# Column norms and row floors on GpSimd for the first similarity graph: one power instead of two, with a separate ready signal for the floors

A Trainium2 kernel in raw Bass, reviewed for correctness before it was run.

## The reference

~~~python
import numpy as np
import jax
import jax.numpy as jnp
def _softmax(x, axis=-1):
    return jax.nn.softmax(x, axis=axis)
def _gelu(x):
    return jax.nn.gelu(x, approximate=True)
def _silu(x):
    return jax.nn.silu(x)
def _sigmoid(x):
    return jax.nn.sigmoid(x)
def _layernorm(x, axis=-1, eps=1e-05):
    m = jnp.mean(x, axis=axis, keepdims=True)
    v = jnp.var(x, axis=axis, keepdims=True)
    return (x - m) / jnp.sqrt(v + eps)
def _scatter_add(tgt, idx, src, axis=0):
    return tgt.at[idx].add(src)
def _segment_sum(src, seg, n):
    return jax.ops.segment_sum(src, seg, n)
kernel_name = 'mk_adj_resnorm_d2_adj_r2_678535'
def setup_inputs(seed: int=0):
    np.random.seed(seed)
    _w = jnp.asarray
    def _rec_inputs():
        import jax
        import jax.numpy as jnp
        _gk = jax.random.key(seed)
        x = -9.229e-05 + 0.9999 * jax.random.normal(jax.random.fold_in(_gk, 1), (128, 64, 512), jnp.float32)
        _a = jax.random.bernoulli(jax.random.fold_in(_gk, 2), 0.0625, (64, 64))
        _a = jnp.logical_or(_a, jnp.swapaxes(_a, -1, -2))
        _a = jnp.logical_or(_a, jnp.eye(64, dtype=bool))
        _af = _a.astype(jnp.float32)
        adj = _af
        return (x, adj)
    x, adj = _rec_inputs()
    def _L0_gnn_setup():
        import jax, jax.numpy as jnp
        import numpy as np
        DIM = 199
        K_HOP = 3
        def _khop_support(n, k):
            A = np.eye(n, dtype=np.float64)
            idx = np.arange(n)
            A[idx, (idx + 1) % n] = 1.0
            A[(idx + 1) % n, idx] = 1.0
            S = np.linalg.matrix_power(A, k)
            return (S > 0).astype(np.float32)
        key = jax.random.key(seed)
        kx, kk = jax.random.split(key)
        batch, n, f = (128, DIM, 512)
        x = jax.random.normal(kx, (batch, n, f), dtype=jnp.float32)
        support = jnp.asarray(_khop_support(n, K_HOP))
        limit = float(np.sqrt(6.0 / (n + n)))
        kernel = jax.random.uniform(kk, (n, n), minval=-limit, maxval=limit, dtype=jnp.float32)
        bias = jnp.zeros((f,), dtype=jnp.float32)
        return {'x': x, 'support': support, 'kernel': kernel, 'bias': bias}
    _L0_gnn_all = _L0_gnn_setup()
    _L0_gnn_in = {k: v for k, v in _L0_gnn_all.items() if k in ('bias',)}
    del _L0_gnn_all
    def _L1_gnn_setup():
        import jax, jax.numpy as jnp
        import numpy as np
        EPS = 1e-08
        def _row_stochastic_causal(A, causal_mask):
            A = A * causal_mask
            deg = jnp.maximum(A.sum(axis=-1, keepdims=True), EPS)
            return A / deg
        key = jax.random.key(seed)
        k = jax.random.split(key, 5)
        B, N, D = (4, 1024, 512)
        s = 1.0 / np.sqrt(D)
        h = jax.random.normal(k[0], (B, N, D), dtype=jnp.float32)
        W_lang = jax.random.normal(k[1], (D, D), dtype=jnp.float32) * s
        W_grav = jax.random.normal(k[2], (D, D), dtype=jnp.float32) * s
        W_V = jax.random.normal(k[3], (D, D), dtype=jnp.float32) * s
        W_O = jax.random.normal(k[4], (D, D), dtype=jnp.float32) * s
        causal_mask = jnp.tril(jnp.ones((N, N), dtype=jnp.float32))
        gate_logit = jnp.zeros((), jnp.float32)
        log_sigma = jnp.zeros((), jnp.float32)
        return {'h': h, 'causal_mask': causal_mask, 'W_lang': W_lang, 'W_grav': W_grav, 'W_V': W_V, 'W_O': W_O, 'gate_logit': gate_logit, 'log_sigma': log_sigma}
    _L1_gnn_all = _L1_gnn_setup()
    _L1_gnn_in = {k: v for k, v in _L1_gnn_all.items() if k in ('W_lang', 'W_grav', 'W_V', 'W_O', 'gate_logit', 'log_sigma')}
    del _L1_gnn_all
    return {'x': x, 'adj': adj, 'L0_gnn_bias': _L0_gnn_in['bias'], 'L1_gnn_W_lang': _L1_gnn_in['W_lang'], 'L1_gnn_W_grav': _L1_gnn_in['W_grav'], 'L1_gnn_W_V': _L1_gnn_in['W_V'], 'L1_gnn_W_O': _L1_gnn_in['W_O'], 'L1_gnn_gate_logit': _L1_gnn_in['gate_logit'], 'L1_gnn_log_sigma': _L1_gnn_in['log_sigma']}
def reference(x, adj, L0_gnn_bias, L1_gnn_W_lang, L1_gnn_W_grav, L1_gnn_W_V, L1_gnn_W_O, L1_gnn_gate_logit, L1_gnn_log_sigma):
    import jax
    import jax.numpy as jnp
    def _L0_gnn_ref(x, support, kernel, bias):
        import jax, jax.numpy as jnp
        import numpy as np
        DIM = 199
        K_HOP = 3
        def _khop_support(n, k):
            A = np.eye(n, dtype=np.float64)
            idx = np.arange(n)
            A[idx, (idx + 1) % n] = 1.0
            A[(idx + 1) % n, idx] = 1.0
            S = np.linalg.matrix_power(A, k)
            return (S > 0).astype(np.float32)
        W = support * kernel
        out = jnp.einsum('bnf,nm->bmf', x, W)
        out = out + bias
        return out
    def _L1_gnn_ref(h, causal_mask, W_lang, W_grav, W_V, W_O, gate_logit, log_sigma):
        import jax, jax.numpy as jnp
        import numpy as np
        EPS = 1e-08
        def _row_stochastic_causal(A, causal_mask):
            A = A * causal_mask
            deg = jnp.maximum(A.sum(axis=-1, keepdims=True), EPS)
            return A / deg
        z_l = jnp.einsum('bnd,ed->bne', h, W_lang)
        z_g = jnp.einsum('bnd,ed->bne', h, W_grav)
        v = jnp.einsum('bnd,ed->bne', h, W_V)
        N = h.shape[-2]
        not_eye = 1.0 - jnp.eye(N, dtype=h.dtype)
        zn = z_l / jnp.maximum(jnp.linalg.norm(z_l, axis=-1, keepdims=True), EPS)
        A_l = jnp.maximum(jnp.einsum('bnd,bmd->bnm', zn, zn), 0.0) * not_eye
        sq = jnp.sum(z_g * z_g, axis=-1, keepdims=True)
        d2 = jnp.maximum(sq + jnp.swapaxes(sq, -1, -2) - 2.0 * jnp.einsum('bnd,bmd->bnm', z_g, z_g), 0.0)
        sigma = jnp.exp(log_sigma)
        A_g = jnp.exp(-d2 / (2.0 * sigma * sigma)) * not_eye
        K_l = _row_stochastic_causal(A_l, causal_mask)
        K_g = _row_stochastic_causal(A_g, causal_mask)
        w_l = jax.nn.sigmoid(gate_logit)
        K = w_l * K_l + (1.0 - w_l) * K_g
        out = jnp.einsum('bnm,bmd->bnd', K, v)
        return jnp.einsum('bnd,ed->bne', out, W_O)
    x = _layernorm(x + _L0_gnn_ref(x, adj, adj, L0_gnn_bias), axis=-1)
    x = _layernorm(x + _L1_gnn_ref(x, adj, L1_gnn_W_lang, L1_gnn_W_grav, L1_gnn_W_V, L1_gnn_W_O, L1_gnn_gate_logit, L1_gnn_log_sigma), axis=-1)
    return x
_drawn_inputs = setup_inputs
def setup_inputs(seed=0):
    import zlib
    import numpy as np
    out = dict(_drawn_inputs(seed))
    spreads = {'L0_gnn_bias': (0.0, 0.1)}
    factors = {}
    for name, (base, spread) in spreads.items():
        noise = np.random.default_rng([zlib.crc32(name.encode()), seed]).standard_normal(out[name].shape)
        drawn = base * np.exp(spread * noise) if base else spread * noise
        out[name] = jnp.asarray(drawn.astype(out[name].dtype))
    for name, factor in factors.items():
        out[name] = (out[name] * factor).astype(out[name].dtype)
    return out
~~~

## The kernel before

This version passed the check below.

Parts that the change does not touch are left out, as marked.

~~~python
import concourse.bass as bass
from concourse import mybir
from contextlib import ExitStack
def bass_two_layer_graph_resnorm(
    nc: bass.Bass,
    x: bass.AP,
    adj: bass.AP,
    bias: bass.AP,
    w_lang: bass.AP,
    w_grav: bass.AP,
    w_v: bass.AP,
    w_o: bass.AP,
    gate_logit: bass.AP,
    log_sigma: bass.AP,
    out: bass.AP,
):
    fp32 = mybir.dt.float32
    fp32r = mybir.dt.float32r
    ALU = mybir.AluOpType
    ACT = mybir.ActivationFunctionType
    B, N, D = x.shape
    R = 128
    NP = 4
    NG = B * N // (R * NP)
    DC = D // R
    GT = NP * R
    LN_EPS = 1e-5
    EPS = 1e-8
    L, G = 0, 1
    NBLK = DC * (DC + 1) // 2
    ROW_AT = [i * DC - i * (i - 1) // 2 for i in range(DC)]
    PROJ = [(L, 3), (L, 0), (L, 2), (L, 1), (G, 3), (G, 0), (G, 2), (G, 1)] + [("u", p) for p in range(NP)]
    NPROJ = len(PROJ)
    WARM_UP = 27
    NRING = 3
    NSETUP = 2 * DC + 2 * DC
    assert NG % 2 == 0 and NPROJ % NRING == 0
    def ring_of(k):
        return (NSETUP + k) % NRING
    x_v = x.rearrange("(g p b) n f -> g (b n) p f", p=NP, b=2)
    out_v = out.rearrange("(g p b) n f -> g (b n) p f", p=NP, b=2)
    ctx = ExitStack()
    with ctx:
        def sb(name, shape, dt=fp32):
            return ctx.enter_context(nc.sbuf_tensor(name, shape, dt))
        def pb(name):
            return ctx.enter_context(nc.psum_tensor(name, [R, 512], fp32))
        def sem(name):
            return ctx.enter_context(nc.semaphore(name))
        ident = sb("ident", [R, R])
        off_diag = sb("off_diag", [R, R])
        adj_bd = sb("adj_bd", [R, R])
        mask = sb("mask", [R, R])
        mix = sb("mix", [R, R])
        mix_hi = sb("mix_hi", [R, R], fp32r)
        mix_lo = sb("mix_lo", [R, R], fp32r)
        bias_bc = sb("bias_bc", [R, D])
        gates = sb("gates", [R, 2])
        gate_e = sb("gate_e", [R, 2])
        gate_t = sb("gate_t", [R, 4])
        inv_2s2 = sb("inv_2s2", [R, 1])
        mixw = sb("mixw", [R, 4])
        pow_half = sb("pow_half", [R, 4])
        T_hi = [sb(f"T_hi{s}", [R, NBLK, R], fp32r) for s in (L, G)]
        T_lo = [sb(f"T_lo{s}", [R, NBLK, R], fp32r) for s in (L, G)]
        M_hi = sb("M_hi", [R, DC, D], fp32r)
        M_lo = sb("M_lo", [R, DC, D], fp32r)
        x_sb = sb("x_sb", [R, NP, D])
        x_hi = sb("x_hi", [R, NP, D], fp32r)
        x_lo = sb("x_lo", [R, NP, D], fp32r)
        h_sb = [sb(f"h_sb{i}", [R, NP, D]) for i in range(2)]
        hT_hi = [sb(f"hT_hi{i}", [R, DC, GT], fp32r) for i in range(2)]
        hT_lo = [sb(f"hT_lo{i}", [R, DC, GT], fp32r) for i in range(2)]
        yT_hi = sb("yT_hi", [R, DC, 2, GT], fp32r)
        yT_lo = sb("yT_lo", [R, DC, 2, GT], fp32r)
        u_hi = sb("u_hi", [R, NP, D], fp32r)
        u_lo = sb("u_lo", [R, NP, D], fp32r)
        P_sb = [sb(f"P_sb{q}", [R, 2, 2, R]) for q in range(2)]
        diag_scr = sb("diag_scr", [R, 4, R])
        S2 = sb("S2", [R, 2, 2, R])
        X0 = sb("X0", [R, 2, R])
        X_l = sb("X_l", [R, 2, R])
        E_g = sb("E_g", [R, 2, R])
        X_g = sb("X_g", [R, 2, R])
        K_l = sb("K_l", [R, 2, R])
        K_sb = sb("K_sb", [R, 2, R])
        KT_hi = [sb(f"KT_hi{q}", [R, 2, R], fp32r) for q in range(2)]
        KT_lo = [sb(f"KT_lo{q}", [R, 2, R], fp32r) for q in range(2)]
        sq = [sb(f"sq{q}", [R, 2, 2]) for q in range(2)]
        sq_floor = [sb(f"sq_floor{q}", [R, 2, 2]) for q in range(2)]
        norms = [sb(f"norms{q}", [R, 2, 2]) for q in range(2)]
        floors = [sb(f"floors{q}", [R, 4]) for q in range(2)]
        sums = sb("sums", [R, 4])
        dens = sb("dens", [R, 4])
        recs = sb("recs", [R, 4])
        coef = sb("coef", [R, 4])
        y_bn = sb("y_bn", [R, NP, 6])
        y_mv = sb("y_mv", [R, NP, 2])
        y_ve = sb("y_ve", [R, NP])
        y_nm = sb("y_nm", [R, NP])
        y_rs = sb("y_rs", [R, NP])
        y_nb = sb("y_nb", [R, NP])
        z_bn = sb("z_bn", [R, NP, 6])
        z_mv = sb("z_mv", [R, NP, 2])
        z_ve = sb("z_ve", [R, NP])
        z_nm = sb("z_nm", [R, NP])
        z_rs = sb("z_rs", [R, NP])
        z_nb = sb("z_nb", [R, NP])
        o_sb = sb("o_sb", [R, NP, D])
        w_raw = [sb("w_raw", [R, DC, D]), o_sb, h_sb[1]]
        yT_w = [t[:, :, :, :].rearrange("p a s t -> p (a s t)") for t in (yT_hi, yT_lo)]
        def half(view, k):
            return view[:, k * DC * D:(k + 1) * DC * D].rearrange("p (c d) -> p c d", c=DC)
        W_hi = [half(yT_w[0], 0), half(yT_w[0], 1), u_hi[:, :, :], hT_hi[1][:, :, :]]
        W_lo = [half(yT_w[1], 0), half(yT_w[1], 1), u_lo[:, :, :], hT_lo[1][:, :, :]]
        ring = [pb(f"ring{i}") for i in range(NRING)]
        bank_x = pb("bank_x")
        bank_k = pb("bank_k")
        bank_p = pb("bank_p")
        bank_pt = pb("bank_pt")
        bank_r = pb("bank_r")
        hT_banks = [bank_x, bank_k, bank_pt, bank_r]
        p_ps = bank_p[:, :].rearrange("r (p s c) -> r p s c", p=2, s=2)
        last_p_ps = bank_x[:, :].rearrange("r (p s c) -> r p s c", p=2, s=2)
        pt_ps = bank_pt[:, :].rearrange("r (p s c) -> r p s c", p=2, s=2)
        row_ps = bank_r[:, 0:2 * R].rearrange("r (p c) -> r p c", p=2)
        kt_ps = bank_pt[:, 0:2 * R].rearrange("r (p c) -> r p c", p=2)
        w_loaded = [sem(f"w_loaded{i}") for i in range(4)]
        adj_zeroed = sem("adj_zeroed")
        adj_loaded = sem("adj_loaded")
        bias_loaded = sem("bias_loaded")
        gates_loaded = sem("gates_loaded")
        ident_ready = sem("ident_ready")
        pow_ready = sem("pow_ready")
        mix_steps = sem("mix_steps")
        gate_exp = sem("gate_exp")
        gate_steps = sem("gate_steps")
        w_hi_done = sem("w_hi_done")
        w_lo_done = sem("w_lo_done")
        setup_done = sem("setup_done")
        setup_hi = sem("setup_hi")
        setup_split = sem("setup_split")
        x0_loaded = [sem(f"x0_loaded{c}") for c in range(2)]
        x_loaded = sem("x_loaded")
        x0_hi_done = sem("x0_hi_done")
        x_hi_done = sem("x_hi_done")
        x_lo_done = sem("x_lo_done")
        l0_done = sem("l0_done")
        y_added = sem("y_added")
        y_counted = sem("y_counted")
        y_stats = sem("y_stats")
        y_ve_done = sem("y_ve_done")
        y_rs_done = sem("y_rs_done")
        y_scale = sem("y_scale")
        h_ready = sem("h_ready")
        hT_done = sem("hT_done")
        hT_hi_done = sem("hT_hi_done")
        hT_split = sem("hT_split")
        proj_done = sem("proj_done")
        proj_hi = sem("proj_hi")
        proj_split = sem("proj_split")
        gram_done = sem("gram_done")
        p_copied = sem("p_copied")
        sq_done = sem("sq_done")
        floor_done = sem("floor_done")
        norm_done = sem("norm_done")
        shift_done = sem("shift_done")
        cols_ready = sem("cols_ready")
        pt_done = sem("pt_done")
        rows_done = sem("rows_done")
        s2_done = sem("s2_done")
        x0_done = sem("x0_done")
        xl_done = sem("xl_done")
        exp_done = sem("exp_done")
        xg_done = sem("xg_done")
        dens_done = sem("dens_done")
        recs_done = sem("recs_done")
        coef_done = sem("coef_done")
        kl_done = sem("kl_done")
        k_done = sem("k_done")
        kt_done = sem("kt_done")
        kt_hi_done = sem("kt_hi_done")
        kt_split = sem("kt_split")
        ku_done = sem("ku_done")
        z_added = sem("z_added")
        z_counted = sem("z_counted")
        z_stats = sem("z_stats")
        z_ve_done = sem("z_ve_done")
        z_rs_done = sem("z_rs_done")
        z_scale = sem("z_scale")
        o_ready = sem("o_ready")
        o_last_ready = sem("o_last_ready")
        stored = [sem(f"stored{p}") for p in range(NP)]
        block = ctx.enter_context(nc.Block())
        def p_bank(g, q):
            return last_p_ps if isinstance(g, int) and g == NG - 1 and q else p_ps
        def parts(hi, lo, hi2, lo2):
            return [(hi, hi2), (hi, lo2), (lo, hi2)]
        def settle(engine):
            engine.nop(nofuse=True)
        @block.sync
        def _(sp):
            sp.dma_start(x_sb[:, 0:2, :], x_v[0][:, 0:2, :]).then_inc(x0_loaded[0], 16)
            sp.wait_ge(adj_zeroed, 1)
            for b in range(2):
                s = slice(b * N, (b + 1) * N)
                sp.dma_start(adj_bd[s, s], adj).then_inc(adj_loaded, 16)
            sp.dma_start(w_raw[0][:, :, :], w_lang.rearrange("(c p) d -> p c d", p=R)).then_inc(w_loaded[0], 16)
            sp.dma_start(bias_bc[:, :], bias.partition_broadcast(R)).then_inc(bias_loaded, 16)
            sp.dma_start(x_sb[:, 2:4, :], x_v[0][:, 2:4, :]).then_inc(x0_loaded[1], 16)
            sp.dma_start(gates[:, 0:1], gate_logit.partition_broadcast(R)).then_inc(gates_loaded, 16)
            sp.dma_start(gates[:, 1:2], log_sigma.partition_broadcast(R)).then_inc(gates_loaded, 16)
            for i, w in ((1, w_grav), (2, w_v)):
                sp.dma_start(w_raw[i][:, :, :], w.rearrange("(c p) d -> p c d", p=R)).then_inc(w_loaded[i], 16)
            sp.wait_ge(w_lo_done, DC)
            sp.dma_start(w_raw[0][:, :, :], w_o.rearrange("(c p) d -> p c d", p=R)).then_inc(w_loaded[3], 16)
            sp.wait_ge(x_lo_done, NP)
            sp.dma_start(x_sb[:, :, :], x_v[1]).then_inc(x_loaded, 16)
            def load(g):
                sp.wait_ge(x_lo_done, NP * g)
# ... lines 221 to 238 left out
        def _(pe):
# ... lines 240 to 249 left out
            def transpose_h(g, par, p):
# ... lines 251 to 256 left out
                    pe.wait_ge(kt_split, 2 * g - 2)
                else:
                    pe.wait_ge(z_added, NP * g - NP)
                for c in range(DC):
                    last = pe.transpose(hT_banks[p][:, c * R:(c + 1) * R], h_sb[par][:, p, c * R:(c + 1) * R], ident[:, :])
                last.then_inc(hT_done, 1)
            def project(g, par, k):
                kind, j = PROJ[k]
                if k == 0:
                    pe.wait_ge(hT_split, NP * g + NP)
                if isinstance(g, int) and g == 0 and k < NRING:
                    pe.wait_ge(setup_split, NSETUP - NRING + 1 + k)
                else:
                    pe.wait_ge(proj_split, NPROJ * g + k - NRING + 1)
                bank = ring[ring_of(k)]
                if kind == "u":
                    s = slice(j * R, (j + 1) * R)
                    terms = [(a[:, i, s], b[:, i, :]) for i in range(DC)
                             for a, b in parts(hT_hi[par], hT_lo[par], M_hi, M_lo)]
                else:
                    terms = [(a[:, ROW_AT[i] + j - i, :], b[:, i, :]) for i in range(j + 1)
                             for a, b in parts(T_hi[kind], T_lo[kind], hT_hi[par], hT_lo[par])]
                for n, (a, b) in enumerate(terms):
                    last = pe.matmul(bank[:, :], a, b, start=n == 0, stop=n == len(terms) - 1)
                last.then_inc(proj_done, 1)
            def gram(g, par, q):
                pe.wait_ge(proj_split, NPROJ * g + 2 * DC)
                if isinstance(g, int) and g == NG - 1:
                    if not q:
                        pe.wait_ge(p_copied, 2 * g)
                elif q:
                    pe.wait_ge(p_copied, 2 * g + q)
                else:
                    pe.wait_ge(y_added, NP * g + 2 * NP)
                for pp in range(2):
                    s = slice((2 * q + pp) * R, (2 * q + pp + 1) * R)
                    terms = [(a[:, i, s], b[:, i, :, s]) for i in range(DC)
                             for a, b in parts(hT_hi[par], hT_lo[par], yT_hi, yT_lo)]
                    for n, (a, b) in enumerate(terms):
                        last = pe.matmul(p_bank(g, q)[:, pp, :, :], a, b, start=n == 0, stop=n == len(terms) - 1)
                last.then_inc(gram_done, 1)
            def transpose_p(g, q):
                d = 2 * g + q
                pe.wait_ge(shift_done, d + 1)
                if q:
                    pe.wait_ge(s2_done, d)
                for pp in range(2):
                    for s in (L, G):
                        last = pe.transpose(pt_ps[:, pp, s, :], P_sb[q][:, pp, s, :], ident[:, :])
                last.then_inc(pt_done, 1)
                pe.wait_ge(cols_ready, d + 1)
                if q:
                    pe.wait_ge(x0_done, d)
                for pp in range(2):
                    last = pe.transpose(row_ps[:, pp, :], norms[q][:, 1, pp:pp + 1].to_broadcast([R, R]), ident[:, :])
                last.then_inc(rows_done, 1)
            def transpose_k(g, q):
                pe.wait_ge(k_done, 2 * g + q + 1)
                pe.wait_ge(s2_done, 2 * g + 2)
                if q:
                    pe.wait_ge(kt_split, 2 * g + 1)
                for pp in range(2):
                    last = pe.transpose(kt_ps[:, pp, :], K_sb[:, pp, :], ident[:, :])
                last.then_inc(kt_done, 1)
            def apply_k(g, p):
                pe.wait_ge(kt_split, 2 * g + p // 2 + 1)
                pe.wait_ge(proj_split, NPROJ * g + 2 * DC + p + 1)
                if p == 1:
                    pe.wait_ge(x0_done, 2 * g + 2)
                elif p >= 2:
                    pe.wait_ge(z_added, NP * g + p - 1)
                bank = (bank_k, bank_r)[p % 2]
                for n, (a, b) in enumerate(parts(KT_hi[p // 2], KT_lo[p // 2], u_hi, u_lo)):
                    last = pe.matmul(bank[:, :], a[:, p % 2, :], b[:, p, :], start=n == 0, stop=n == 2)
                last.then_inc(ku_done, 1)
            def step(g, par, tail=True):
                project(g, par, 0)
                if tail:
                    transpose_p(g - 1, 0)
                project(g, par, 1)
                project(g, par, 2)
                project(g, par, 3)
                if tail:
                    transpose_p(g - 1, 1)
                project(g, par, 4)
                if tail:
                    transpose_k(g - 1, 0)
                project(g, par, 5)
                project(g, par, 6)
                if tail:
                    apply_k(g - 1, 0)
                    apply_k(g - 1, 1)
                project(g, par, 7)
                if tail:
                    transpose_k(g - 1, 1)
                layer0(g + 1, 0)
                layer0(g + 1, 1)
                project(g, par, 8)
                if tail:
                    apply_k(g - 1, 2)
                    apply_k(g - 1, 3)
                layer0(g + 1, 2)
                layer0(g + 1, 3)
                project(g, par, 9)
                project(g, par, 10)
                gram(g, par, 0)
                transpose_h(g + 1, 1 - par, 0)
                transpose_h(g + 1, 1 - par, 1)
                project(g, par, 11)
# ... lines 366 to 368 left out
            at = 0
            def setup(cols, terms, split_by=None, split_before=0):
                nonlocal at
                if at >= NRING:
                    pe.wait_ge(setup_split, at - NRING + 1)
                for n, (a, b) in enumerate(terms):
                    if split_by is not None and n % 3 == 0:
                        pe.wait_ge(split_by, split_before + n // 3 + 1)
                    last = pe.matmul(ring[at % NRING][:, 0:cols], a, b, start=n == 0, stop=n == len(terms) - 1)
# ... lines 378 to 380 left out
            for _ in range(WARM_UP):
                pe.transpose(bank_r[:, 0:R], ident[:, :], ident[:, :])
            pe.wait_ge(mix_steps, 5)
            for s in (L, G):
                layer0(0, 2 * s)
                layer0(0, 2 * s + 1)
                for i in range(DC):
                    setup(D - i * R, [(a[:, e, i * R:(i + 1) * R], b[:, e, i * R:D]) for e in range(DC)
                                      for a, b in parts(W_hi[s], W_lo[s], W_hi[s], W_lo[s])],
                          w_lo_done if i == 0 else None, DC * s)
            pe.wait_ge(w_loaded[3], 16)
            for e in range(DC):
# ... lines 393 to 395 left out
                for f in range(DC):
                    last = pe.transpose(ring[at % NRING][:, f * R:(f + 1) * R],
                                        w_raw[0][:, f, e * R:(e + 1) * R], ident[:, :])
                last.then_inc(setup_done, 1)
                at += 1
# ... lines 401 to 403 left out
            for i in range(DC):
                setup(D, [(a[:, e, i * R:(i + 1) * R], b[:, e, :]) for e in range(DC)
                          for a, b in parts(W_hi[2], W_lo[2], W_hi[3], W_lo[3])],
                      setup_split if i == 0 else None, 2 * DC)
            step(0, 0, tail=False)
            step(1, 1)
# ... lines 410 to 452 left out
        def _(act):
# ... lines 454 to 484 left out
            def scale_l(g, q):
                act.wait_ge(coef_done, 2 * g + q + 1)
                for pp in range(2):
                    last = act.activation(K_l[:, pp, :], X_l[:, pp, :], ACT.Copy, scale=coef[:, pp:pp + 1])
                last.then_inc(kl_done, 1)
            def hi_kt(g, q):
# ... lines 491 to 616 left out
        def _(dve):
            def add_y(g, par, q):
# ... lines 619 to 625 left out
                    dve.bn_stats(y_bn[:, p, :], h_sb[par][:, p, :]).then_inc(y_counted, 1)
                dve.wait_ge(y_counted, NP * g + 2 * q + 2)
                settle(dve)
                for p in duo:
                    last = dve.bn_aggr(y_mv[:, p, :], y_bn[:, p, :])
                last.then_inc(y_stats, 1)
            def lo_hT(g, par, p):
                dve.wait_ge(hT_hi_done, NP * g + p + 1)
                s = slice(p * R, (p + 1) * R)
                dve.tensor_tensor(hT_lo[par][:, :, s], hT_banks[p][:, :].rearrange("p (c r) -> p c r", c=DC),
                                  hT_hi[par][:, :, s], ALU.subtract).then_inc(hT_split, 1)
            def lo_proj(g, k):
                dve.wait_ge(proj_hi, NPROJ * g + k + 1)
                dve.tensor_tensor(proj_dst(k, 1), ring[ring_of(k)][:, :], proj_dst(k, 0),
                                  ALU.subtract).then_inc(proj_split, 1)
            def diagonals(g, q):
                dve.wait_ge(p_copied, 2 * g + q + 1)
                if q:
                    dve.wait_ge(sq_done, 2 * g + q)
                for pp in range(2):
                    for s in (L, G):
                        last = dve.tensor_tensor_reduce(
                            out=diag_scr[:, 2 * pp + s, :], in0=P_sb[q][:, pp, s, :], in1=ident[:, :], scale=1.0,
                            scalar=0.0, op0=ALU.mult, op1=ALU.add, accum_out=sq[q][:, s, pp:pp + 1])
                last.then_inc(sq_done, 1)
                dve.wait_ge(sq_done, 2 * g + q + 1)
                settle(dve)
                for pp in range(2):
                    last = dve.tensor_scalar(P_sb[q][:, pp, G, :], P_sb[q][:, pp, G, :], sq[q][:, G, pp:pp + 1], None,
                                             ALU.subtract)
                last.then_inc(shift_done, 1)
            def similarities(g, q):
                d = 2 * g + q
                dve.wait_ge(pt_done, d + 1)
                dve.tensor_tensor(S2[:, :, :, :], pt_ps, P_sb[q][:, :, :, :], ALU.add).then_inc(s2_done, 1)
                dve.wait_ge(rows_done, d + 1)
                dve.wait_ge(s2_done, d + 1)
                dve.scalar_tensor_tensor(X0[:, :, :], S2[:, :, L, :], 0.0, row_ps, ALU.max,
                                         ALU.mult).then_inc(x0_done, 1)
                dve.wait_ge(x0_done, d + 1)
                for pp in range(2):
                    last = dve.tensor_tensor_reduce(
                        out=X_l[:, pp, :], in0=X0[:, pp, :], in1=mask[:, :], scale=1.0, scalar=0.0,
                        op0=ALU.mult, op1=ALU.add, accum_out=sums[:, pp:pp + 1])
                last.then_inc(xl_done, 1)
            def coefficients(g, q):
                d = 2 * g + q
                dve.wait_ge(exp_done, d + 1)
                for pp in range(2):
                    last = dve.scalar_tensor_tensor(X_g[:, pp, :], E_g[:, pp, :], 1.0, mask[:, :], ALU.min, ALU.mult,
                                                    accum_out=sums[:, 2 + pp:3 + pp])
                last.then_inc(xg_done, 1)
                dve.wait_ge(xg_done, d + 1)
                dve.wait_ge(xl_done, d + 1)
                dve.tensor_tensor(dens[:, :], sums[:, :], floors[q][:, :], ALU.max).then_inc(dens_done, 1)
                dve.wait_ge(dens_done, d + 1)
                dve.reciprocal(recs[:, :], dens[:, :]).then_inc(recs_done, 1)
                dve.wait_ge(recs_done, d + 1)
                dve.tensor_tensor(coef[:, :], recs[:, :], mixw[:, :], ALU.mult).then_inc(coef_done, 1)
            def combine(g, q):
                dve.wait_ge(coef_done, 2 * g + q + 1)
                dve.wait_ge(kl_done, 2 * g + q + 1)
                for pp in range(2):
                    last = dve.scalar_tensor_tensor(K_sb[:, pp, :], X_g[:, pp, :], coef[:, 2 + pp:3 + pp],
                                                    K_l[:, pp, :], ALU.mult, ALU.add)
                last.then_inc(k_done, 1)
            def lo_kt(g, q):
                dve.wait_ge(kt_hi_done, 2 * g + q + 1)
                dve.tensor_tensor(KT_lo[q][:, :, :], kt_ps, KT_hi[q][:, :, :], ALU.subtract).then_inc(kt_split, 1)
            def add_z_pair(g, par, p):
                dve.wait_ge(ku_done, NP * g + p + 1)
                if not (isinstance(g, int) and g == 0):
                    dve.wait_ge(stored[p], 16 * g)
                dve.tensor_tensor(o_sb[:, p, :], (bank_k, bank_r)[p % 2][:, :], h_sb[par][:, p, :],
                                  ALU.add).then_inc(z_added, 1)
            def count_z_pair(g, p):
                dve.wait_ge(z_added, NP * g + p + 1)
                dve.bn_stats(z_bn[:, p, :], o_sb[:, p, :]).then_inc(z_counted, 1)
            def gather_z(g, q):
                dve.wait_ge(z_counted, NP * g + 2 * q + 2)
                settle(dve)
                for p in (2 * q, 2 * q + 1):
                    last = dve.bn_aggr(z_mv[:, p, :], z_bn[:, p, :])
                last.then_inc(z_stats, 1)
            def add_z(g, par, q):
                for p in (2 * q, 2 * q + 1):
                    add_z_pair(g, par, p)
            def count_z(g, q):
                for p in (2 * q, 2 * q + 1):
                    count_z_pair(g, p)
                gather_z(g, q)
            def step(g, par, tail=True):
                if tail:
                    diagonals(g - 1, 1)
                lo_proj(g, 0)
                if tail:
                    similarities(g - 1, 0)
                lo_proj(g, 1)
                if tail:
                    coefficients(g - 1, 0)
                lo_proj(g, 2)
                if tail:
                    combine(g - 1, 0)
                lo_proj(g, 3)
                if tail:
                    similarities(g - 1, 1)
                    coefficients(g - 1, 1)
                    lo_kt(g - 1, 0)
                lo_proj(g, 4)
# ... lines 735 to 758 left out
            dve.wait_ge(ident_ready, 2)
            dve.tensor_scalar(off_diag[:, :], ident[:, :], -1.0, 1.0, ALU.mult, ALU.add).then_inc(mix_steps, 1)
            dve.wait_ge(adj_loaded, 32)
            dve.tensor_tensor(mix[:, :], adj_bd[:, :], adj_bd[:, :], ALU.mult).then_inc(mix_steps, 1)
            dve.wait_ge(mix_steps, 2)
            dve.tensor_tensor(mix[:, :], mix[:, :], ident[:, :], ALU.add).then_inc(mix_steps, 1)
            dve.wait_ge(mix_steps, 3)
            dve.tensor_copy(mix_hi[:, :], mix[:, :]).then_inc(mix_steps, 1)
# ... lines 767 to 773 left out
            def lo_row(s, i):
# ... lines 775 to 779 left out
                if i < DC - 1:
                    b = slice(first + 1, first + DC - i)
                    last = dve.scalar_tensor_tensor(
                        T_lo[s][:, b, :], bank[:, R:D - i * R].rearrange("p (b c) -> p b c", c=R), 2.0,
                        T_hi[s][:, b, :], ALU.mult, ALU.subtract)
                last.then_inc(setup_split, 1)
            def split_x0(c):
# ... lines 787 to 789 left out
            split_x0(0)
            dve.tensor_tensor(mask[:, :], adj_bd[:, :], off_diag[:, :], ALU.mult).then_inc(mix_steps, 1)
            lo_weight(0, 0, DC)
            split_x0(1)
# ... lines 794 to 801 left out
            dve.wait_ge(gate_exp, 1)
            dve.tensor_scalar(gate_t[:, 0:1], gate_e[:, 0:1], 1.0, None, ALU.add)
            dve.scalar_tensor_tensor(gate_t[:, 1:2], gate_e[:, 1:2], 2.0, gate_e[:, 1:2], ALU.mult,
                                     ALU.mult).then_inc(gate_steps, 1)
            dve.wait_ge(gate_steps, 1)
            dve.reciprocal(gate_t[:, 2:4], gate_t[:, 0:2]).then_inc(gate_steps, 1)
            dve.wait_ge(gate_steps, 2)
            dve.tensor_copy(inv_2s2[:, :], gate_t[:, 3:4])
            dve.tensor_copy(mixw[:, 0:2], gate_t[:, 2:3].to_broadcast([R, 2]))
            dve.tensor_scalar(mixw[:, 2:4], gate_t[:, 2:3].to_broadcast([R, 2]), -1.0, 1.0, ALU.mult,
                              ALU.add).then_inc(gate_steps, 1)
            dve.wait_ge(gate_steps, 3)
# ... lines 814 to 835 left out
            similarities(g - 1, 0)
            lo_proj(g, 1)
            coefficients(g - 1, 0)
            lo_proj(g, 2)
            combine(g - 1, 0)
            lo_proj(g, 3)
            similarities(g - 1, 1)
            coefficients(g - 1, 1)
            lo_kt(g - 1, 0)
            lo_proj(g, 4)
            combine(g - 1, 1)
            lo_proj(g, 5)
            lo_proj(g, 6)
            lo_kt(g - 1, 1)
            add_z(g - 1, 0, 0)
            lo_proj(g, 7)
            add_z(g - 1, 0, 1)
            count_z(g - 1, 0)
            diagonals(g, 0)
            count_z(g - 1, 1)
            diagonals(g, 1)
            similarities(g, 0)
            coefficients(g, 0)
            lo_proj(g, 8)
            combine(g, 0)
            similarities(g, 1)
            lo_proj(g, 9)
            lo_kt(g, 0)
            coefficients(g, 1)
            combine(g, 1)
            lo_proj(g, 10)
            add_z(g, 1, 0)
            lo_kt(g, 1)
            count_z(g, 0)
            lo_proj(g, 11)
            for p in range(2, NP):
                add_z_pair(g, 1, p)
                count_z_pair(g, p)
            gather_z(g, 1)
            dve.wait_ge(z_scale, 2 * g + 2)
            settle(dve)
            dve.tensor_scalar(o_sb[:, NP - 1, :], o_sb[:, NP - 1, :], z_rs[:, NP - 1:NP], z_nb[:, NP - 1:NP], ALU.mult,
                              ALU.add).then_inc(o_last_ready, 1)
        @block.gpsimd
        def _(pool):
            def split_x(g, p):
                pool.wait_ge(x_hi_done, 2 * g + p // 2 - 1)
                pool.tensor_tensor(x_lo[:, p, :], x_sb[:, p, :], x_hi[:, p, :], ALU.subtract).then_inc(x_lo_done, 1)
            def scale_of(stats, ve_done, rs_done, scale, mv, ve, nm, rs, nb, d, q):
                pq = slice(2 * q, 2 * q + 2)
                pool.wait_ge(stats, d + 1)
                settle(pool)
                pool.tensor_scalar(ve[:, pq], mv[:, pq, 1], LN_EPS, None, ALU.add).then_inc(ve_done, 1)
                pool.wait_ge(ve_done, d + 1)
                pool.tensor_tensor(rs[:, pq], ve[:, pq], pow_half[:, 2:4], ALU.pow).then_inc(rs_done, 1)
                pool.tensor_scalar(nm[:, pq], mv[:, pq, 0], -1.0, None, ALU.mult).then_inc(rs_done, 1)
                pool.wait_ge(rs_done, 2 * d + 2)
                pool.tensor_tensor(nb[:, pq], nm[:, pq], rs[:, pq], ALU.mult).then_inc(scale, 1)
            def scale_y(g, q):
                scale_of(y_stats, y_ve_done, y_rs_done, y_scale, y_mv, y_ve, y_nm, y_rs, y_nb, 2 * g + q, q)
            def scale_z(g, q):
                scale_of(z_stats, z_ve_done, z_rs_done, z_scale, z_mv, z_ve, z_nm, z_rs, z_nb, 2 * g + q, q)
            def columns(g, q):
                d = 2 * g + q
                pool.wait_ge(sq_done, d + 1)
                settle(pool)
                for c in range(2):
                    last = pool.tensor_scalar(sq_floor[q][:, c, :], sq[q][:, L, :], EPS * EPS, None, ALU.max)
                last.then_inc(floor_done, 1)
                pool.wait_ge(floor_done, d + 1)
                pool.tensor_tensor(norms[q][:, :, :], sq_floor[q][:, :, :],
                                   pow_half[:, :].rearrange("r (a b) -> r a b", a=2), ALU.pow).then_inc(norm_done, 1)
                pool.wait_ge(norm_done, d + 1)
                settle(pool)
                pool.tensor_scalar(floors[q][:, 0:2], norms[q][:, 0, :], 2 * EPS, None, ALU.mult).then_inc(cols_ready, 1)
            def step(g, tail=True):
                if tail:
                    columns(g - 1, 1)
                for p in range(NP):
                    split_x(g + 1, p)
                for q in range(2):
                    if tail:
                        scale_z(g - 1, q)
                    scale_y(g + 1, q)
                columns(g, 0)
            pool.memset(adj_bd[:, :], 0.0).then_inc(adj_zeroed, 1)
            pool.memset(ident[:, :], 0.0).then_inc(ident_ready, 1)
            pool.wait_ge(ident_ready, 1)
            pool.affine_select(out=ident[:, :], in_=ident[:, :], compare_op=ALU.not_equal, fill=1.0, base=0,
                               pattern=[[-1, R]], channel_multiplier=1).then_inc(ident_ready, 1)
            pool.memset(pow_half[:, 0:2], 0.5)
            pool.memset(pow_half[:, 2:4], -0.5)
            pool.memset(floors[0][:, 2:4], EPS)
            pool.memset(floors[1][:, 2:4], EPS).then_inc(pow_ready, 1)
            pool.wait_ge(pow_ready, 1)
            for q in range(2):
                scale_y(0, q)
            step(0, tail=False)
            step(1)
            with pool.Fori(2, NG - 2, 1) as g:
                step(g)
            step(NG - 2)
            g = NG - 1
            columns(g - 1, 1)
            scale_z(g - 1, 0)
            columns(g, 0)
            scale_z(g - 1, 1)
            columns(g, 1)
            for q in range(2):
                scale_z(g, q)
_INS = ['x', 'adj', 'L0_gnn_bias', 'L1_gnn_W_lang', 'L1_gnn_W_grav', 'L1_gnn_W_V', 'L1_gnn_W_O', 'L1_gnn_gate_logit',
        'L1_gnn_log_sigma']
_OUTS = [((128, 64, 512), 'float32')]
def kernel(**inputs):
    import numpy as _np
    import concourse.bacc as _bacc
    from concourse import mybir as _mybir
    from concourse.bass_utils import run_bass_kernel_spmd as _run
    nc = _bacc.Bacc("TRN2", target_bir_lowering=False, num_devices=1)
    arrays, args = {}, []
    for name in _INS:
        a = _np.ascontiguousarray(inputs[name])
        arrays[f"in_{name}_dram"] = a
        args.append(nc.dram_tensor(f"in_{name}_dram", a.shape, _mybir.dt.from_np(a.dtype), kind="ExternalInput").ap())
    for i, (shape, dtype) in enumerate(_OUTS):
        dt = _mybir.dt.from_np(_np.dtype(dtype))
        args.append(nc.dram_tensor(f"out_{i}_dram", shape, dt, kind="ExternalOutput").ap())
    bass_two_layer_graph_resnorm(nc, *args)
    r = _run(nc, [arrays], core_ids=[0])
    got = tuple(r.results[0][f"out_{i}_dram"] for i in range(len(_OUTS)))
    return got[0]
~~~

## The change

The `columns` stage takes the floored squared norm to the power -0.5 only, and derives the floor of the row sum as `2 * EPS * sq_floor * inv_norm`, which equals `2 * EPS * norm`. The inverse norms are signalled through `cols_ready` as soon as the power ends, so TensorE can begin its row transposes earlier. The floors follow under their own semaphore, `floors_ready`, on which VectorE waits just before it uses them. The exponent tile shrinks to the two -0.5 columns that are still needed.

~~~diff
--- before.py
+++ after.py
@@ -59,9 +59,9 @@
         gate_e = sb("gate_e", [R, 2])
         gate_t = sb("gate_t", [R, 4])
         inv_2s2 = sb("inv_2s2", [R, 1])
         mixw = sb("mixw", [R, 4])
-        pow_half = sb("pow_half", [R, 4])
+        pow_neg_half = sb("pow_neg_half", [R, 2])
         T_hi = [sb(f"T_hi{s}", [R, NBLK, R], fp32r) for s in (L, G)]
         T_lo = [sb(f"T_lo{s}", [R, NBLK, R], fp32r) for s in (L, G)]
         M_hi = sb("M_hi", [R, DC, D], fp32r)
         M_lo = sb("M_lo", [R, DC, D], fp32r)
@@ -86,10 +86,11 @@
         K_sb = sb("K_sb", [R, 2, R])
         KT_hi = [sb(f"KT_hi{q}", [R, 2, R], fp32r) for q in range(2)]
         KT_lo = [sb(f"KT_lo{q}", [R, 2, R], fp32r) for q in range(2)]
         sq = [sb(f"sq{q}", [R, 2, 2]) for q in range(2)]
-        sq_floor = [sb(f"sq_floor{q}", [R, 2, 2]) for q in range(2)]
-        norms = [sb(f"norms{q}", [R, 2, 2]) for q in range(2)]
+        sq_floor = [sb(f"sq_floor{q}", [R, 2]) for q in range(2)]
+        inv_norm = [sb(f"inv_norm{q}", [R, 2]) for q in range(2)]
+        sq_eps = [sb(f"sq_eps{q}", [R, 2]) for q in range(2)]
         floors = [sb(f"floors{q}", [R, 4]) for q in range(2)]
         sums = sb("sums", [R, 4])
         dens = sb("dens", [R, 4])
         recs = sb("recs", [R, 4])
@@ -162,9 +163,10 @@
         gram_done = sem("gram_done")
         p_copied = sem("p_copied")
         sq_done = sem("sq_done")
         floor_done = sem("floor_done")
-        norm_done = sem("norm_done")
+        sq_eps_done = sem("sq_eps_done")
+        floors_ready = sem("floors_ready")
         shift_done = sem("shift_done")
         cols_ready = sem("cols_ready")
         pt_done = sem("pt_done")
         rows_done = sem("rows_done")
@@ -307,9 +309,9 @@
                 pe.wait_ge(cols_ready, d + 1)
                 if q:
                     pe.wait_ge(x0_done, d)
                 for pp in range(2):
-                    last = pe.transpose(row_ps[:, pp, :], norms[q][:, 1, pp:pp + 1].to_broadcast([R, R]), ident[:, :])
+                    last = pe.transpose(row_ps[:, pp, :], inv_norm[q][:, pp:pp + 1].to_broadcast([R, R]), ident[:, :])
                 last.then_inc(rows_done, 1)
             def transpose_k(g, q):
                 pe.wait_ge(k_done, 2 * g + q + 1)
                 pe.wait_ge(s2_done, 2 * g + 2)
@@ -676,8 +678,9 @@
                                                     accum_out=sums[:, 2 + pp:3 + pp])
                 last.then_inc(xg_done, 1)
                 dve.wait_ge(xg_done, d + 1)
                 dve.wait_ge(xl_done, d + 1)
+                dve.wait_ge(floors_ready, d + 1)
                 dve.tensor_tensor(dens[:, :], sums[:, :], floors[q][:, :], ALU.max).then_inc(dens_done, 1)
                 dve.wait_ge(dens_done, d + 1)
                 dve.reciprocal(recs[:, :], dens[:, :]).then_inc(recs_done, 1)
                 dve.wait_ge(recs_done, d + 1)
@@ -886,9 +889,9 @@
                 pool.wait_ge(stats, d + 1)
                 settle(pool)
                 pool.tensor_scalar(ve[:, pq], mv[:, pq, 1], LN_EPS, None, ALU.add).then_inc(ve_done, 1)
                 pool.wait_ge(ve_done, d + 1)
-                pool.tensor_tensor(rs[:, pq], ve[:, pq], pow_half[:, 2:4], ALU.pow).then_inc(rs_done, 1)
+                pool.tensor_tensor(rs[:, pq], ve[:, pq], pow_neg_half[:, :], ALU.pow).then_inc(rs_done, 1)
                 pool.tensor_scalar(nm[:, pq], mv[:, pq, 0], -1.0, None, ALU.mult).then_inc(rs_done, 1)
                 pool.wait_ge(rs_done, 2 * d + 2)
                 pool.tensor_tensor(nb[:, pq], nm[:, pq], rs[:, pq], ALU.mult).then_inc(scale, 1)
             def scale_y(g, q):
@@ -898,17 +901,17 @@
             def columns(g, q):
                 d = 2 * g + q
                 pool.wait_ge(sq_done, d + 1)
                 settle(pool)
-                for c in range(2):
-                    last = pool.tensor_scalar(sq_floor[q][:, c, :], sq[q][:, L, :], EPS * EPS, None, ALU.max)
-                last.then_inc(floor_done, 1)
+                pool.tensor_scalar(sq_floor[q][:, :], sq[q][:, L, :], EPS * EPS, None, ALU.max).then_inc(floor_done, 1)
                 pool.wait_ge(floor_done, d + 1)
-                pool.tensor_tensor(norms[q][:, :, :], sq_floor[q][:, :, :],
-                                   pow_half[:, :].rearrange("r (a b) -> r a b", a=2), ALU.pow).then_inc(norm_done, 1)
-                pool.wait_ge(norm_done, d + 1)
-                settle(pool)
-                pool.tensor_scalar(floors[q][:, 0:2], norms[q][:, 0, :], 2 * EPS, None, ALU.mult).then_inc(cols_ready, 1)
+                pool.tensor_tensor(inv_norm[q][:, :], sq_floor[q][:, :], pow_neg_half[:, :],
+                                   ALU.pow).then_inc(cols_ready, 1)
+                pool.tensor_scalar(sq_eps[q][:, :], sq_floor[q][:, :], 2 * EPS, None, ALU.mult).then_inc(sq_eps_done, 1)
+                pool.wait_ge(cols_ready, d + 1)
+                pool.wait_ge(sq_eps_done, d + 1)
+                pool.tensor_tensor(floors[q][:, 0:2], sq_eps[q][:, :], inv_norm[q][:, :],
+                                   ALU.mult).then_inc(floors_ready, 1)
             def step(g, tail=True):
                 if tail:
                     columns(g - 1, 1)
                 for p in range(NP):
@@ -922,10 +925,9 @@
             pool.memset(ident[:, :], 0.0).then_inc(ident_ready, 1)
             pool.wait_ge(ident_ready, 1)
             pool.affine_select(out=ident[:, :], in_=ident[:, :], compare_op=ALU.not_equal, fill=1.0, base=0,
                                pattern=[[-1, R]], channel_multiplier=1).then_inc(ident_ready, 1)
-            pool.memset(pow_half[:, 0:2], 0.5)
-            pool.memset(pow_half[:, 2:4], -0.5)
+            pool.memset(pow_neg_half[:, :], -0.5)
             pool.memset(floors[0][:, 2:4], EPS)
             pool.memset(floors[1][:, 2:4], EPS).then_inc(pow_ready, 1)
             pool.wait_ge(pow_ready, 1)
             for q in range(2):
~~~

## The check

The check is the build for the chip, then a run in the instruction-level simulator with its race detector on. The run must end, and the outputs must be finite and agree with the reference within bounds. The ways it can end:

A. it passes
B. a data race: two accesses to the same memory (SBUF, PSUM or DRAM) that nothing orders, a PSUM bank conflict among them
C. a semaphore race: a wait that different increments can meet, or an increment or clear that is not ordered with a wait and can change what the wait sees
D. deadlock or hang: instructions wait on each other for ever, whether the build finds the cycle, the simulator stops, or the run times out
E. NaN or inf turns up in an output or on the way
F. wrong values: finite, but they differ from the reference by more than the check allows
G. a read of memory that was never written or still holds another tile's data, or an access out of bounds
H. the build refuses the kernel: no space, an operand or instruction that the hardware rules do not allow, or a check of the builder such as low-precision accumulation
I. the chip stops the program with an error

## The review, before the run

The main risk is ordering. Before the change, `cols_ready` was raised by the write of `floors`, so it covered both norms and floors. It is now raised by the power alone, so the floors need an edge of their own.

**`floors[q]`, write to read.** Pool writes it with `.then_inc(floors_ready, 1)`. The only reader shown is the `dens` operation, now preceded by `dve.wait_ge(floors_ready, d + 1)`. Pool calls `columns` in the order d = 0, 1, 2, ... (`columns(g - 1, 1)`, then `columns(g, 0)`), one increment per call, so d + 1 means exactly that call. The epilogue keeps this order. With NG = 16 the last wait is 32, and 32 increments are made. Columns 2:4 are set by memsets that complete at `pow_ready`, which Pool waits on before any `columns` call.

**`floors[q]`, reuse.** The next write to the same q is at d + 2, behind `pool.wait_ge(sq_done, d + 1)` for the new d. That increment comes from `diagonals(g + 1, q)`, which VectorE runs after `coefficients(g, q)`, where it has already waited on `dens_done`. This is closed.

**`inv_norm[q]`.** The power writes it and raises `cols_ready`. TensorE waits `cols_ready >= d + 1` before the broadcast transposes. Pool reads it for the floors after its own wait on `cols_ready`. Overwriting at d + 2 needs both readers finished. TensorE's read is covered by `rows_done`, which VectorE waits on in `similarities`. Pool's read is covered by `floors_ready`, which VectorE waits on in `coefficients`. Both waits precede the `sq_done` increment that admits the overwrite.

**`sq_floor[q]` and `sq_eps[q]`.** `sq_floor` is read by the power and by the `2 * EPS` multiply, both after `floor_done`. Both completions are awaited (`cols_ready`, `sq_eps_done`) before the call ends. `sq_eps` is read once, by the floors multiply, and its next write is behind the same `floors_ready`, VectorE, `sq_done` chain. The two in-flight Pool instructions write different tensors.

**`sq[q]`.** Pool's read ends at `floor_done`, ahead of the power. The chain `cols_ready`, `rows_done`, VectorE then reaches the next `diagonals` write.

**Dropped nop.** `settle(pool)` no longer precedes the floors operation. That operation is now a `tensor_tensor` behind two explicit waits. It has the same form as the `nb` multiply after `rs_done`, which has no `settle` and passed. The `settle` after `sq_done` remains. This spot deserves the least trust, because what `settle` protects is not stated, but the data edge itself comes from the waits.

**Deadlock.** Between `cols_ready` and `floors_ready` Pool waits only on its own two operations. VectorE's new wait sits after `rows_done`, which already required the same `columns` call. No cycle is added.

**Semaphores.** `sq_eps_done`, `cols_ready`, `floor_done` and `floors_ready` each have one incrementing instruction per d, on one engine. No wait can be met by a foreign increment. The net gain is one semaphore.

**Shapes.** `sq[q][:, L, :]`, `sq_floor`, `inv_norm`, `sq_eps`, `floors[q][:, 0:2]` and `pow_neg_half` are all [128, 2]. `rs[:, pq]` is two wide as well. `inv_norm[q][:, pp:pp + 1]` is [128, 1], as the old slice was. SBUF use is about 201 KB per partition, against about 213 KB usable (208 KiB). The left-out parts are assumed not to name `pow_half` or `norms`, and every use shown was converted.

**Numerics.** sq * 2e-8 * sq^-0.5 equals 2e-8 * sqrt(sq). The smallest product is 1e-16 * 2e-8 = 2e-24, a normal fp32 value. Its inverse norm is 1e8, so the smallest floor is about 2e-16. The floor stays positive, so `reciprocal` stays finite. Only rounding differs from the old form.

Chances: A 93%, B 2%, C 1%, D 1%, E 0.5%, F 1%, G 0.5%, H 0.9%, I 0.1%.

Forecast: A

## The result

The version passed the check.

## Why

The change splits one signal into two. Before, `cols_ready` was raised by the write of `floors`, so it covered both the inverse norms and the floors. After, it is raised by the power alone. Every reader of the floors therefore needs an edge of its own.

**Floors, write to read.** Pool ends each `columns` call with a multiply into `floors[q][:, 0:2]` that carries `.then_inc(floors_ready, 1)`. VectorE now has `dve.wait_ge(floors_ready, d + 1)` before the `dens` operation. There is one increment per call, the calls come in order of d, and NG is 16, so 32 increments meet a last wait of 32. Without that wait, `rows_done` would prove only the power, and nothing shown would order the floors write with its reader. That variant was not run.

**Reuse two calls later.** The floors multiply is now Pool's last reader of `inv_norm[q]` and `sq_eps[q]`, and Pool never waits on `floors_ready` itself. The overwrite at d + 2 is still ordered. VectorE passes `floors_ready` in `coefficients(g, q)` and `rows_done` in `similarities(g, q)`, then runs `diagonals(g + 1, q)`. That raises the `sq_done` for which Pool waits at `pool.wait_ge(sq_done, d + 1)`. So the one added VectorE wait guards the read and the reuse together.

**Inside the call.** The power and the `2 * EPS` multiply both follow `pool.wait_ge(floor_done, d + 1)` and write different tensors. The floors multiply follows waits on `cols_ready` and `sq_eps_done`. Dropping the second would leave only program order behind its read of `sq_eps`; that was not run.

**No cycle.** Between raising `cols_ready` and raising `floors_ready`, Pool waits only on its own two operations, which are already issued. TensorE needs only the earlier signal. VectorE's new wait stands after `rows_done`, which already needed the same call.

**Counts.** Each of `floor_done`, `cols_ready`, `sq_eps_done` and `floors_ready` is raised by one instruction per call, so no wait can be met by a different increment.

**Numerics.** With s the floored square, 2e-8 · s · s^-0.5 equals 2e-8 · sqrt(s), the old floor. At s = 1e-16 the product s · 2e-8 is 2e-24, a normal fp32 number, and the floor is about 2e-16. `dens` stays positive and `reciprocal` stays finite.

**What is not settled.** The pass says little about the exact value of the floor. It enters through a max with a row sum of non-negative terms, and where that sum is zero the terms are zero too, so for such a row any positive floor with a finite reciprocal gives the same row. The purpose of the removed `settle(pool)` is not stated. The run shows only that this check passes without it.

## On a chip

A simulator pass leaves open how closely GpSimd's `ALU.pow` with exponent -0.5 agrees on the chip; nothing shown gives its accuracy. It also leaves open whether the dropped `settle(pool)` guarded anything there. The Trainium skill's "GPSIMD Engine Reference" says that consecutive Pool instructions are no barrier between cores, but each new operation reads and writes the same partitions and its Pool-to-Pool data edges inside `columns` have semaphore waits, so that hazard is not opened.

## The review in hindsight

The review forecast A and was right. The deciding step was to see that `cols_ready` no longer covers the floors, and then to follow the new `floors_ready` wait both forward to `dens` and onward to the overwrite at d + 2. The second half is easy to skip, because Pool itself never waits on `floors_ready`.

The review said that the memsets of columns 2:4 "complete at `pow_ready`". Only the memset of `floors[1][:, 2:4]` carries the increment. Those of `pow_neg_half` and `floors[0]` come before it on Pool, so its completion covers them too. The version before had the same arrangement for `pow_half` and passed.

The review rightly put least trust in the dropped `settle(pool)`. It compared that place with the `nb` multiply after `rs_done`, which has the same form and no `settle`.

## What to carry to other kernels

When a semaphore's increment moves to an earlier instruction, list everything that the old increment covered and see that something else, such as a signal of its own on which its readers wait, covers each later write. Then check the reuse as well: the readers of a buffer may have changed, and what admits the next overwrite by a compute instruction must cover the completion of every one of them. When a formula is replaced by an algebraically equal one, work out the smallest and largest intermediate values and see that each stays a normal, finite number.
